# A change to a kernel

A Trainium2 kernel in raw Bass. Each change is traced through the code before it is run; then its result is given, and at the end why.

## The inputs

From the reference program:

~~~python
kernel_name = 'mk_macaron_d2_jaxref_r8_3252b5'
~~~

The reference program's inputs, by name, type and shape:

~~~text
L0_attn_x: float32 [16, 256, 128]
L0_attn_w_qkv: float32 [384, 128]
L0_attn_w_gated: float32 [128, 128]
L0_attn_w_proj: float32 [128, 128]
L0_attn_gn_weight: float32 [128]
L0_attn_gn_bias: float32 [128]
L0_ffn_rW1: float32 [128, 512]
L0_ffn_rb1: float32 [512]
L0_ffn_rW2: float32 [512, 512]
L0_ffn_rb2: float32 [512]
L0_ffn_rW3: float32 [512, 8]
L0_ffn_rb3: float32 [8]
L0_ffn_eW1: float32 [8, 128, 512]
L0_ffn_eb1: float32 [8, 512]
L0_ffn_eW2: float32 [8, 512, 128]
L0_ffn_eb2: float32 [8, 128]
L1_attn_w_qkv: float32 [384, 128]
L1_attn_w_proj: float32 [128, 128]
L1_attn_b_proj: float32 [128]
L1_ffn_wq: float32 [128, 128]
L1_ffn_wk: float32 [128, 128]
L1_ffn_wv: float32 [128, 128]
L1_ffn_wp: float32 [128, 128]
L1_ffn_wo: float32 [128, 128]
L1_ffn_ln1_g: float32 [128]
L1_ffn_ln1_b: float32 [128]
L1_ffn_ln2_g: float32 [128]
L1_ffn_ln2_b: float32 [128]
L1_ffn_sel_w: float32 [128, 32]
L1_ffn_keys: float32 [32, 128, 128]
L1_ffn_values: float32 [32, 128, 128]
~~~

## The kernel

This version passes the check below. Parts that the changes do not touch are left out, as marked.

~~~python
from contextlib import ExitStack
import numpy as np
import concourse.bass as bass
from concourse import mybir
F32 = mybir.dt.float32
F32R = mybir.dt.float32r
BF16 = mybir.dt.bfloat16
U32 = mybir.dt.uint32
I32 = mybir.dt.int32
ALU = mybir.AluOpType
ACT = mybir.ActivationFunctionType
AX = mybir.AxisListType
P = 128
B, T, C = 16, 256, 128
# ... lines 15 to 20 left out
FILL = 8
# ... lines 22 to 25 left out
QUARTET = 4
# ... lines 27 to 33 left out
RUNS = ((0, 3), (3, 2), (5, 1))
# ... lines 35 to 58 left out
def is_first(s, at=0):
    return isinstance(s, int) and s == at
def within(s, first, last):
    return not isinstance(s, int) or first <= s <= last
def before(item, n=1):
# ... lines 64 to 66 left out
def routed_ffn(nc, tag, x_sb, k, w):
    G, GT, NB = B // 2, 4, 4
    S = E0 * CAP
# ... lines 70 to 72 left out
    W = GT * P
    HR, KR = 4, 3
    x_g = x_sb[:, :, :].rearrange("p (g t) c -> p g t c", t=GT)
    with ExitStack() as ctx:
# ... lines 77 to 96 left out
        stack = [k.qs[:, n, :, :].rearrange("p h t -> p (h t)").bitcast(F32) for n in range(2)]
        turned = [half[:, 0:GT * NW * P].rearrange("p (t v c) -> p t v c", t=GT, v=NW) for half in stack]
# ... lines 99 to 146 left out
        zero, zero_set, zero_in = a.sb("zero", [P, FILL * C]), a.sem("zero_set"), a.sem("zero_in")
# ... lines 148 to 151 left out
        def _(sp):
            if w.load is not None:
                w.load_router(sp)
                w.load_rest(sp)
                w.load(sp)
# ... lines 157 to 159 left out
            for n in range(REGION // (2 * P * FILL)):
                sp.dma_start(region[n], zero[:, :]).then_inc(zero_in, 16)
# ... lines 162 to 386 left out
        def _(act):
# ... lines 388 to 449 left out
            if w.load is not None:
                nc.scalar.activation(w.rw1_hi[:, :], w.rw1[:, :], ACT.Copy).then_inc(w.router_hi_ready, 1)
            for s in range(G + 3):
                group, q, e = s - 1, (s - 2) // 2, 4 * (s % 2)
                route, given, expert, closed = s < G, 0 <= group < G, 2 <= s < G + 2, s >= 4 and s % 2 == 0
                if s == 0:
                    take_x(0)
                    act.wait_ge(w.router_loaded, w.router_count)
                    if w.load is not None:
# ... lines 459 to 511 left out
        def _(dve):
            def ln_measure(g):
                if g:
                    dve.wait_ge(xn_ready, g * GT)
                if w.load is not None and g == 0:
                    dve.wait_ge(k.x_first, 16)
                if w.load is not None and g == 1:
# ... lines 519 to 635 left out
            if w.load is not None:
# ... lines 637 to 639 left out
            if w.load is not None:
# ... lines 641 to 643 left out
            for s in range(G + 3):
                group, q, e = s - 1, (s - 2) // 2, 4 * (s % 2)
                route, given, expert, closed = s < G, 0 <= group < G, 2 <= s < G + 2, s >= 4 and s % 2 == 0
                if s == 0:
                    route_hidden(0, "h1", 1)
                    route_hidden(0, "h1", 3)
                    if w.load is not None:
# ... lines 651 to 680 left out
                else:
                    if closed:
                        residual(q - 1, 0)
                    if s == G + 2:
                        nc.vector.memset(stack[0][32:64, :], 0.0)
# ... lines 686 to 712 left out
                if s == 0:
                    dve.wait_ge(w.experts_loaded, w.experts_count)
                    if w.load is not None:
                        w.split_positions(dve)
        @block.gpsimd
        def _(pool):
# ... lines 719 to 742 left out
            nc.gpsimd.memset(zero[:, :], 0.0).then_inc(zero_set, 1)
# ... lines 744 to 748 left out
            for s in range(G + 1):
# ... lines 750 to 760 left out
                if s == 1 and w.load is not None:
# ... lines 762 to 766 left out
            if w.load is not None:
# ... lines 768 to 770 left out
            for n, (last, tile, rows) in enumerate((((G // 2 - 2, 1), stack[1], slice(32, 64)), ((G // 2 - 2, 1), stack[1], slice(64, ROWS)),
                                                    ((G // 2 - 1, 0), stack[0], slice(64, ROWS)))):
# ... lines 773 to 813 left out
STACKED = 16 * 2 * len(RUNS)
# ... lines 815 to 842 left out
def retention(nc, tag, x_sb, k, io):
# ... lines 844 to 846 left out
    with ExitStack() as ctx:
# ... lines 848 to 875 left out
        emptied.update(q=desk_turned, k=desk_turned)
        desk = Bench(a.ps("desk", [P, 2, 512]), a.sem("desk_filled"), emptied, order)
        (loaded, vm_zero, ln_stats, ln_aggr, ln_veps, ln_rstd, xn_ready, q_ready, k_ready, part0, rest0,
         part1, parts_ready, bounced, stacked, sd_filled, so_filled, masked, copied, av_done, y_stats, y_aggr, dm_ready,
         qv_ready, y_veps, y_rstd, ga_ready, nb_ready, yn_ready, gated_ready, x_done, gnw_ready) = [a.sem(n) for n in (
             "loaded vm_zero ln_stats ln_aggr ln_veps ln_rstd xn_ready q_ready k_ready part0 rest0 "
             "part1 parts_ready bounced stacked sd_filled so_filled masked copied av_done y_stats y_aggr dm_ready "
# ... lines 883 to 890 left out
        def _(sp):
# ... lines 892 to 895 left out
            for i in range(B):
# ... lines 897 to 902 left out
                if i:
                    sp.wait_ge(stacked, i * LANDED)
                for u, dst in enumerate((qs, ks)):
                    sp.dma_start(dst[0:USED, par, :, :].rearrange("s h t -> s (h t)"),
                                 scratch[par, u].rearrange("n (d h) t -> (n d) (h t)", h=H)).then_inc(stacked, 16)
            sp.wait_ge(stacked, B * LANDED)
        @block.tensor
        def _(pe):
            def scores(i, r, half):
                par, n = i % 2, (i * QUAD + r) * 2 + half
                if r == 0 and half == 0:
                    pe.wait_ge(stacked, (i + 1) * LANDED)
# ... lines 915 to 1236 left out
                    nc.gpsimd.tensor_tensor(qk[:, 1, :], kp[:, 0, :], kp[:, 1, :], ALU.add).then_inc(k_ready, 1)
            pool.wait_ge(k.loaded, k.loaded_count)
            normal(0)
            for s in range(LAST + 1):
                for n in range(NS):
                    small(s, n)
def head_at(hs):
    return (hs % QUAD) * QUAD + hs // QUAD
SLID = H // QUAD
OFFSETS, BAND = 2 * T, T + P - 1
def slides(hs):
    return hs % QUAD == 1
def slid_before(hs):
    return (hs + 2) // QUAD
class Distances:
    def __init__(self, nc, a, io):
        self.nc, self.io = nc, io
        self.ms = a.sb("ms", [ROWS, SLID, OFFSETS], BF16)
        self.scratch = nc.dram_tensor("ms_scratch", (3, P, OFFSETS), BF16, kind="Internal").ap()
        self.loaded, self.zeroed, self.made, self.split, self.bounced, self.stacked = [a.sem(n) for n in (
            "ms_loaded", "ms_zeroed", "ms_made", "ms_split", "ms_bounced", "ms_stacked")]
    def place(self, room):
        words = room.rearrange("p e c -> p (e c)")
        self.pe, self.wp = words[:, 0:OFFSETS], words[:, OFFSETS:OFFSETS + P]
        self.rest = words[:, 2 * OFFSETS:3 * OFFSETS]
        self.parts = words[:, 3 * OFFSETS:3 * OFFSETS + 3 * OFFSETS // 2].bitcast(BF16).rearrange("p (n m) -> p n m", n=3)
    def load(self, sp):
        sp.dma_start(self.pe, self.io["pex"]).then_inc(self.loaded, 16)
        sp.dma_start(self.wp, self.io["wpc"]).then_inc(self.loaded, 16)
    def zero(self, pool):
        for n, rows in enumerate((slice(32, 64), slice(64, ROWS))):
            self.nc.gpsimd.memset(self.ms[rows, :, :].rearrange("p a m -> p (a m)"), 0.0).then_inc(self.zeroed, 1)
            pool.wait_ge(self.zeroed, n + 1)
    def product(self, pe, bank):
        pe.wait_ge(self.loaded, 32)
        self.nc.tensor.matmul(bank, self.wp, self.pe, start=True, stop=True).then_inc(self.made, 1)
    def cut(self, dve, bank):
        nc = self.nc
        dve.wait_ge(self.made, 1)
        nc.vector.tensor_copy(self.parts[:, 0, :], bank).then_inc(self.split, 1)
        dve.wait_ge(self.split, 1)
        nc.vector.tensor_tensor(self.rest, bank, self.parts[:, 0, :], ALU.subtract).then_inc(self.split, 1)
        dve.wait_ge(self.split, 2)
# ... lines 1280 to 1295 stand in the diff
    w.small_loaded, w.small_count = a.sem("small_loaded"), 32
    w.wp_loaded, w.wp_split, w.wp_bounced, w.ws_stacked, w.ws_zeroed = [a.sem(n) for n in (
        "wp_loaded", "wp_split", "wp_bounced", "ws_stacked", "ws_zeroed")]
    scratch = nc.dram_tensor("wp_scratch", (6, P, C), BF16, kind="Internal").ap()
    def load(sp):
        sp.dma_start(w.wp[:, :, :], io["wp"]).then_inc(w.wp_loaded, 16)
        sp.dma_start(w.selw[:, :], io["selw"]).then_inc(w.small_loaded, 16)
        sp.dma_start(w.ln[:, :], io["ln"]).then_inc(w.small_loaded, 16)
        sp.wait_ge(w.wp_split, 4)
        sp.dma_start(scratch.rearrange("n c f -> c n f"), w.wp_parts[:, :, :, :].rearrange("c n u f -> c (n u) f"))\
            .then_inc(w.wp_bounced, 16)
        sp.wait_ge(w.wp_bounced, 16)
        sp.wait_ge(w.ws_zeroed, 2)
        for first, run in RUNS:
            for u in range(2):
                sp.dma_start(w.ws[first * HD:(first + run) * HD, u, :, :].rearrange("s h f -> s (h f)"),
                             slots_of(scratch[u], run, 2 * P * C, C)).then_inc(w.ws_stacked, 16)
        sp.wait_ge(w.small_loaded, w.small_count)
        sp.wait_ge(w.ws_stacked, STACKED)
    def split(dve):
        dve.wait_ge(w.wp_loaded, 16)
        nc.vector.tensor_copy(w.wp_parts[:, 0, :, :], w.wp[:, :, :]).then_inc(w.wp_split, 1)
        dve.wait_ge(w.wp_split, 1)
        nc.vector.tensor_tensor(w.wp_rest[:, :, :], w.wp[:, :, :], w.wp_parts[:, 0, :, :], ALU.subtract)\
            .then_inc(w.wp_split, 1)
        dve.wait_ge(w.wp_split, 2)
        nc.vector.tensor_copy(w.wp_parts[:, 1, :, :], w.wp_rest[:, :, :]).then_inc(w.wp_split, 1)
        dve.wait_ge(w.wp_split, 3)
        nc.vector.tensor_tensor(w.wp_parts[:, 2, :, :], w.wp_rest[:, :, :], w.wp_parts[:, 1, :, :], ALU.subtract)\
            .then_inc(w.wp_split, 1)
    w.load_positions, w.split_positions = load, split
def relative_ffn(nc, tag, x_sb, k, w, io, ahead=None, then=None, out=None):
    with ExitStack() as ctx:
        opening = Opening(nc, Pool_(nc, ctx, f"{tag}o"), k, w, io, None if out is None else w.room[:, 20:20 + 2 * TT, :])
        with ExitStack() as pair:
            lead = None
            if ahead is not None:
                lead = Lead(nc, Pool_(nc, pair, f"{tag}l"), f"{tag}l", x_sb, k, w, io, opening.src)
                ahead(lead, opening.kv)
            relative_attention(nc, f"{tag}a", x_sb, k, io, w, opening, lead)
        mixture(nc, f"{tag}m", x_sb, k, w, opening, then, out)
class Forerun:
    COUNT = 2
    QK, REST = (14, 27), (17, 29)
    def __init__(self, nc, a, tag, x_sb, k, io, room):
# ... lines 1341 to 1356 left out
        (self.loaded, self.wq_scaled, self.ln_stats, self.ln_aggr, self.ln_veps, self.ln_rstd, self.xn_ready, self.filled, self.taken,
         self.rest0, self.part1, self.parts_ready, self.bounced, self.stacked) = [a.sem(n) for n in (
             "loaded wq_scaled ln_stats ln_aggr ln_veps ln_rstd xn_ready filled taken rest0 part1 parts_ready bounced "
             "stacked").split()]
    def load(self, sp):
        sp.dma_start(self.wq[:, :, :], self.io["w5"].rearrange("p (n c) -> p n c", c=C)).then_inc(self.loaded, 16)
    def write(self, sp, i):
        if i:
            sp.wait_ge(self.stacked, i * LANDED)
        sp.wait_ge(self.parts_ready, i + 1)
        write_slots(sp, self.parts, self.scratch[i % 2], self.bounced)
    def read(self, sp, i):
        sp.wait_ge(self.bounced, (i + 1) * BOUNCED)
        for u, dst in enumerate((self.k.qs, self.k.ks)):
            sp.dma_start(dst[0:USED, i, :, :].rearrange("s h t -> s (h t)"),
                         self.scratch[i % 2, u].rearrange("n (d h) t -> (n d) (h t)", h=H)).then_inc(self.stacked, 16)
    def finish(self, sp):
        self.read(sp, 0)
        sp.wait_ge(self.stacked, LANDED)
# ... lines 1376 to 1460 left out
def plain_attention(nc, tag, x_sb, k, io, begun, lead, room):
# ... lines 1462 to 1468 left out
    with ExitStack() as ctx:
# ... lines 1470 to 1498 left out
        ln_stats, ln_aggr, ln_veps, ln_rstd, xn_ready, rest0, part1, parts_ready, bounced, stacked = (
            begun.ln_stats, begun.ln_aggr, begun.ln_veps, begun.ln_rstd, begun.xn_ready, begun.rest0, begun.part1,
            begun.parts_ready, begun.bounced, begun.stacked)
# ... lines 1502 to 1514 left out
        def at(s, n, slot, first=0):
# ... lines 1516 to 1521 left out
        def _(sp):
# ... lines 1523 to 1538 left out
            for s in range(MADE, B + 3):
# ... lines 1540 to 1543 left out
                if MADE <= s < B:
                    if s >= 1:
                        sp.wait_ge(stacked, s * LANDED)
# ... lines 1547 to 1551 left out
                    for u, dst in enumerate((queries(s), keys(s))):
                        sp.dma_start(dst[0:USED, :, :].rearrange("s h t -> s (h t)"),
                                     scratch[s % 2, u].rearrange("n (d h) t -> (n d) (h t)", h=H)).then_inc(stacked, 16)
                if s == MADE:
                    lead.load(sp)
# ... lines 1557 to 1561 left out
            sp.wait_ge(stacked, B * LANDED)
            for half in range(2):
                sp.wait_ge(moved[half], B * MOVED)
            sp.wait_ge(lead.stacked, LANDED)
        @block.tensor
        def _(pe):
            def scores(i, n):
                r, jj, t = n // QUAD, n // 2 % 2, n % 2
                g = i * NS + n
                if n == 0:
                    pe.wait_ge(stacked, (i + 1) * LANDED)
# ... lines 1573 to 1961 left out
class Lead:
    def __init__(self, nc, a, tag, x_sb, k, w, io, src):
# ... lines 1964 to 1975 left out
        (self.loaded, self.wq_scaled, self.vm_zero, self.pe_split, self.ln_stats, self.ln_aggr, self.ln_veps, self.ln_rstd,
         self.ln_minus, self.ln_shift, self.src_ready, self.xn_ready, self.part1, self.rest1, self.part2, self.parts_ready, self.bounced, self.stacked, self.passed, self.wo_halved) = [
             a.sem(n) for n in (
                 "loaded wq_scaled vm_zero pe_split ln_stats ln_aggr ln_veps ln_rstd ln_minus ln_shift src_ready xn_ready "
                 "part1 rest1 part2 parts_ready bounced stacked passed wo_halved").split()]
# ... lines 1981 to 1983 left out
    def load(self, sp):
        io = self.io
        sp.dma_start(self.wq[:, :, :], io["w4"].rearrange("p (n c) -> p n c", c=C)).then_inc(self.loaded, 16)
        sp.dma_start(self.wo[:, :], io["w4p"]).then_inc(self.loaded, 16)
        sp.dma_start(self.yn[:, :], io["pe"]).then_inc(self.loaded, 16)
        sp.dma_start(self.turn[:, :, :], io["turn"]).then_inc(self.loaded, 16)
    def write(self, sp, i):
        if i >= 1:
            sp.wait_ge(self.stacked, i * LANDED)
# ... lines 1993 to 1995 left out
    def read(self, sp, i):
        sp.wait_ge(self.bounced, (i + 1) * BOUNCED)
        for u, dst in enumerate((self.k.qs, self.k.ks)):
            sp.dma_start(dst[0:USED, self.buffer(i), :, :].rearrange("s h t -> s (h t)"),
                         self.scratch[i % 2, u].rearrange("n (d h) t -> (n d) (h t)", h=H)).then_inc(self.stacked, 16)
# ... lines 2001 to 2022 left out
    def root(self, pool, i):
# ... lines 2024 to 2037 left out
        nc.gpsimd.tensor_tensor(self.nb[:, :, :], self.minus[:, :].unsqueeze(1).to_broadcast([P, 2, TT]), self.rstd[:, :, :], ALU.mult)\
            .then_inc(self.ln_shift, 1)
    def normal_tokens(self, act, i):
        act.wait_ge(self.ln_shift, i + 1)
# ... lines 2042 to 2044 left out
    def normal_twice(self, act, i):
        act.wait_ge(self.ln_shift, i + 1)
        for t in range(TT):
            self.nc.scalar.activation(self.xn[:, t, :], self.x_b[:, i, t, :], ACT.Identity, scale=self.rstd[:, 1, t:t + 1],
                                      bias=self.nb[:, 1, t:t + 1]).then_inc(self.xn_ready, 1)
    def turn_tokens(self, pe, i, bank):
        for t in range(TT):
            mm = self.nc.tensor.transpose(bank[:, t * P:(t + 1) * P], self.xn[:, t, :], self.k.ident)
        return mm
    def project_heads(self, pe, i, bank):
        if i == 0:
            pe.wait_ge(self.loaded, self.loads)
            pe.wait_ge(self.wq_scaled, 1)
        for u in range(2):
            mm = self.nc.tensor.matmul(bank[:, u * T:(u + 1) * T], self.wq[:, u, :], self.xt[:, :], start=True, stop=True)
        return mm
    def project_values(self, pe, i, bank):
        for t in range(TT):
            mm = self.nc.tensor.matmul(bank[:, t * P:(t + 1) * P], self.xt[:, t * P:(t + 1) * P], self.wq[:, 2, :], start=True,
                                       stop=True)
        return mm
    def take_tokens(self, act, i, bank):
        if i == 0:
            act.wait_ge(self.w.small_loaded, self.w.small_count)
        return self.nc.scalar.activation(self.xt[:, :], bank[:, 0:T], ACT.Identity, scale=self.w.ln[:, 0:1], bias=self.w.ln[:, 1:2])
    def take_heads(self, act, i, bank):
        if i >= 2:
            act.wait_ge(self.bounced, (i - 1) * BOUNCED)
        self.nc.scalar.activation(self.parts[:, i % 2, 0, :, :], bank.rearrange("p (u t) -> p u t", u=2), ACT.Copy)\
            .then_inc(self.part1, 1)
    def take_values(self, act, i, bank):
        if i == 0:
            act.wait_ge(self.vm_zero, 1)
        for t in range(TT):
            last = self.nc.scalar.activation(heads_of((self.vm, i % 2, t)),
                                             bank[:, t * P:(t + 1) * P].rearrange("p (j r d) -> p r j d", r=QUAD, d=HD), ACT.Copy)
        return last
    def rest_of_heads(self, dve, i, bank):
        dve.wait_ge(self.part1, i + 1)
        if i:
            dve.wait_ge(self.parts_ready, i)
        return self.nc.vector.tensor_tensor(self.rest[:, :, :], bank.rearrange("p (u t) -> p u t", u=2),
                                            self.parts[:, i % 2, 0, :, :], ALU.subtract)
    def second_part(self, act, i):
        self.nc.scalar.activation(self.parts[:, i % 2, 1, :, :], self.rest[:, :, :], ACT.Copy).then_inc(self.part2, 1)
    def third_part(self, eng, i):
        eng.wait_ge(self.part2, i + 1)
        eng.tensor_tensor(self.parts[:, i % 2, 2, :, :], self.rest[:, :, :], self.parts[:, i % 2, 1, :, :],
# ... lines 2093 to 2099 stand in the diff
        self.nc, self.k, self.w, self.io, self.a = nc, k, w, io, a
        groups, room = (B - SENT) // TT, w.room
        last = a.sb("last", [P, TT * T])[:, :] if last is None else last[:, :, :].rearrange("p n c -> p (n c)")
        self.x2d = [room[:, 8 + n * 2 * TT:8 + (n + 1) * 2 * TT, :].rearrange("p n c -> p (n c)") for n in range(groups - 1)] + [last]
        self.gates = [room[:, 16 + n, :].rearrange("p (n e) -> p n e", e=E1) for n in range(groups)]
        self.left = room[:, 16 + groups, 0:TT * E1].rearrange("p (t e) -> p t e", e=E1)
        self.kv = a.sb("kv", [P, 2, E1, P])
        self.src = a.sb("src", [P, B, TT, C])
        self.xr = self.src[:, :, :, :].rearrange("p b t c -> p (b t) c").rearrange("p (r n) c -> p r n c", n=QUARTET)
        self.x_in, self.rows = [a.sem(f"x_in{n}") for n in range(self.XB)], {}
        self.x2, self.x2s = a.sb("x2", [P, self.X2B, TT, C]), a.sb("x2s", [P, T])
        self.s1, self.nb = a.sb("s1", [P, TT, C]), a.sb("nb", [P, TT])
        self.stats, self.mv = a.sb("stats", [P, TT, 6]), a.sb("mv", [P, TT, 2])
        self.veps, self.rstd = a.sb("veps", [P, TT]), a.sb("rstd", [P, TT])
        self.sel, self.best = a.sb("sel", [P, TT, E1]), a.sb("best", [P, TT, 8])
        self.half, self.row = w.half, w.row
        self.index, self.number = a.sb("index", [P, TT, 8], U32), a.sb("number", [P, TT, TOPK])
        self.one = a.sb("one", [P, TT, TOPK, E1])
        self.masks = a.sb("masks", [P, TT + 2, E1], BF16)
        self.mask = self.masks[:, 1:TT + 1, :]
        self.offs = a.sb("offs", [P, E1], BF16)
        self.over, self.count = a.sb("over", [E1, SHARE // P]), a.sb("count", [E1, 1])
        self.spread, self.ends = a.sb("spread", [E1, P], BF16), a.sb("ends", [E1, 2 * E1], BF16)
        self.passed, self.width = a.sb("passed", [P, E1]), a.sb("width", [P, E1])
        self.pair, self.table = a.sb("pair", [P, 2]), a.sb("table", [1, 2 * P], I32)
        self.spare = a.sb("spare", [P, 2])
        (self.s1_stats, self.s1_aggr, self.s1_veps, self.s1_rstd, self.s1_minus, self.s1_shift, self.x2_ready, self.gate_step,
         self.sums_ready, self.offs_ready, self.row_ready, self.table_step, self.table_turn,
         self.table_ready, self.keys_in, self.values_in, self.gates_ready) = [a.sem(n) for n in (
             "s1_stats s1_aggr s1_veps s1_rstd s1_minus s1_shift x2_ready gate_step sums_ready offs_ready row_ready "
             "table_step table_turn table_ready keys_in values_in gates_ready").split()]
        self.sent = [a.sem(f"sent{n}") for n in range(self.X2B)]
    def registers(self, eng, name, r, part):
        held = [eng.alloc_register(f"{self.a.tag}_{name}{r}_{n}") for n in range(2 * QUARTET)]
        eng.load(held, self.table[0:1, part * P + r * QUARTET:part * P + (r + 2) * QUARTET])
        last = REGION - P if part == 0 else (E1 - 1) * P
        return [eng.snap(reg, donate=True, min_val=0, max_val=last) for reg in held]
    def all_sent(self, eng, batches):
        for n in range(self.X2B):
            eng.wait_ge(self.sent[n], len(range(n, batches, self.X2B)) * self.DISPATCHED)
    def load(self, sp, r):
        if r % 2 == 0:
            both = self.registers(sp, "row", r, 0)
            self.rows[r], self.rows[r + 1] = both[:QUARTET], both[QUARTET:]
        for n in range(QUARTET):
            sp.dma_start(self.xr[:, r % self.XB, n, :], self.w.slots[bass.ds(self.rows[r][n], P), :]).then_inc(self.x_in[r % self.XB], 16)
# ... lines 2146 to 2266 left out
    def place_rows(self, dve, i):
        with self.nc.allow_low_precision(reason="a sum with one term that is not zero, a whole number"):
# ... lines 2269 to 2313 left out
def relative_attention(nc, tag, x_sb, k, io, w, opening, lead=None):
# ... lines 2315 to 2319 left out
    far = w.far
    with ExitStack() as ctx:
        a = Pool_(nc, ctx, tag)
        if lead is None:
            far.place(opening.kv[:, 0, :, :])
        led, lead = lead is not None, lead or Lead(nc, a, f"{tag}l", x_sb, k, w, io, opening.src)
        xt, src, vm, yn, turn, pe_hi, pe_lo, wo = (lead.xt, lead.src, lead.vm, lead.yn, lead.turn, lead.pe_hi, lead.pe_lo, lead.wo)
        stacked, vm_zero, pe_split = lead.stacked, lead.vm_zero, lead.pe_split
# ... lines 2328 to 2358 left out
        START = 2 if led else 0
        MADE = 5 if led else 0
# ... lines 2361 to 2364 left out
        def relating(it, n, ahead=AHEAD):
# ... lines 2366 to 2373 left out
            return e[0] < B - 1
        def nth_slid(b, hs):
            return b[0] * SLID + hs // QUAD
        def nth_plain(b, hs):
            return b[0] * PLAIN + hs - slid_before(hs)
        def nth_unit(b, hs):
            return b[0] * UNITS + hs + slid_before(hs)
        def emptied(eng, n):
            if n < 2:
                if n == 0 and not led:
                    eng.wait_ge(far.split, 4)
                return
            i, at = divmod(n - 2, UNITS)
            hs = at - (at + 3) // (QUAD + 1)
            if at % (QUAD + 1) == 2:
                eng.wait_ge(ur_moved, i * SLID + hs // QUAD + 1)
            else:
                eng.wait_ge(ur_turned, i * H + hs + 1)
        def placed(it):
            return it[0] - 5 if 0 <= it[0] - 5 < SENT else None
        def run(step, ahead):
            if led:
                for n in range(NR):
                    ahead((1, 1), n)
            for s in range(START, Pipeline.LAST + 1):
                step((s, s % 2))
        @block.sync
        def _(sp):
            def shift(i, hs):
                if not 0 <= i < B:
                    return
                e = nth_slid((i, i % 2), hs)
                u, turn_ = e % 2, e // 2
                sp.wait_ge(ur_turned, i * H + hs + 1)
                sp.wait_ge(ur_moved, e + 1)
                if turn_:
                    sp.wait_ge(slid_in[u], 16 * turn_)
                sp.dma_start(slide[u].rearrange("t p j -> p t j")[:, :, 0:BAND], band[:, u, :, :]).then_inc(band_out[u], 16)
                sp.wait_ge(band_out[u], 16 * (turn_ + 1))
                if turn_:
                    old, last = divmod(e - 2, SLID)
                    sp.wait_ge(nm_ready, old * NR + last * QUAD + 2)
                whole = slide[u]
# ... lines 2417 to 2424 stand in the diff
                i = s - 1
                if (1 if led else 0) <= i < B:
                    if i >= 2:
# ... lines 2428 to 2440 stand in the diff
            opening.all_sent(sp, SENT)
            sp.wait_ge(opening.table_ready, 1)
            for r in range(opening.EARLY // 2):
                opening.load(sp, r)
            sp.wait_ge(sr.emptied, sr.done((B - 1, (B - 1) % 2), 13))
            sp.wait_ge(rr_lo_ready, B * PLAIN)
            opening.fetch(sp, 1)
            for r in range(opening.EARLY // 2, opening.EARLY):
                opening.load(sp, r)
        @block.tensor
        def _(pe):
            if led:
                pe.sem_inc(desk.filled, MADE)
            def fill(it, name):
                pe.wait_ge(desk.emptied, desk.nth(it, name))
                return desk.bank(it, name)
            def relate(b, hs):
                if hs == 0:
                    pe.wait_ge(stacked, b[0] * LANDED + LANDED)
                n, h = nth_unit(b, hs), head_at(hs)
                emptied(pe, n)
                for u in range(2):
                    mm = nc.tensor.matmul(ur_ps[:, n % 2, u * T:(u + 1) * T], w.ws[:, u, h, :], qs[0:ROWS, lead.buffer(b[0]), h, :],
                                          start=True, stop=True)
                mm.then_inc(ur_filled, 1)
            def reach(b, hs, t):
                if nth_slid(b, hs) == 0 and t == 0 and not led:
                    pe.wait_ge(far.stacked, 16 * len(RUNS))
                n, first = nth_unit(b, hs) + t, P * (TT - 1 - t)
                emptied(pe, n)
                nc.tensor.matmul(ur_ps[:, n % 2, 0:BAND], qs[0:ROWS, lead.buffer(b[0]), head_at(hs), t * P:(t + 1) * P],
                                 far.ms[:, hs // QUAD, first:first + BAND], start=True, stop=True).then_inc(ur_filled, 1)
            def scores(b, n):
                r, jj, t = n // QUAD, n // 2 % 2, n % 2
                pe.wait_ge(sr.emptied, sr.nth(b, n))
                if t == 0:
                    pe.wait_ge(rr_lo_ready, nth_plain(b, n + 2))
                for x in range(2):
                    h = (2 * jj + x) * QUAD + r
                    out = sr.bank(b, n)[:, x * T:(x + 1) * T]
                    alone = slides(n - t + x)
                    mm = nc.tensor.matmul(out, qs[0:ROWS, lead.buffer(b[0]), h, t * P:(t + 1) * P], ks[0:ROWS, lead.buffer(b[0]), h, :],
                                          start=True, stop=alone)
# ... lines 2484 to 2512 left out
            def small(it, n):
# ... lines 2514 to 2523 left out
                if n == VALUES - 1 and e:
                    out = fill(it, "o")
                    pe.wait_ge(yn_ready, e[0] + 1)
                    if is_first(e[0]):
# ... lines 2528 to 2541 left out
                if n == 11 and it[0] == 0 and not led:
                    far.product(pe, ur_ps[:, 0, :])
# ... lines 2544 to 2561 left out
            def step(it):
                if attend(it) and is_first(attend(it)[0]):
# ... lines 2564 to 2591 left out
        def _(act):
# ... lines 2593 to 2613 left out
            def small(it, n):
# ... lines 2615 to 2626 left out
                if n == 0 and p and led and p[0] == 1:
# ... lines 2628 to 2672 left out
            act.wait_ge(w.small_loaded, w.small_count)
            run(step, rounded)
        @block.vector
        def _(dve):
            dve.sem_inc(tr[0].emptied, 1)
            def maxima(b, n):
                dve.wait_ge(sr.filled, sr.nth(b, n))
                t, hs = n % 2, n - n % 2 + 1
                if slides(hs):
                    e = nth_slid(b, hs)
                    nc.vector.tensor_reduce(nm[:, n % SB, 0:1], sr.bank(b, n)[:, 0:T], AX.X, ALU.max, negate=True)
                    if t == 0:
                        dve.wait_ge(slid_in[e % 2], 16 * (e // 2 + 1))
                    nc.vector.tensor_tensor_reduce(minus[:, n % SB, :], sr.bank(b, n)[:, T:2 * T], slid[:, e % 2, t, :], -1.0, 3.0e38,
                                                   ALU.add, ALU.min, accum_out=nm[:, n % SB, 1:2]).then_inc(nm_ready, 1)
                    return
                nc.vector.tensor_reduce(nm[:, n % SB, :], sr.bank(b, n).rearrange("p (x s) -> p x s", x=2), AX.X,
                                        ALU.max, negate=True).then_inc(nm_ready, 1)
            def rotate(b, hs):
                n, o = nth_unit(b, hs), nth_plain(b, hs)
                dve.wait_ge(ur_filled, n + 1)
                if o >= 2:
                    dve.wait_ge(rr_ready, o - 1)
                nc.vector.tensor_tensor(tmp[:, o % 2, :, :], ur_ps[:, n % 2, :].rearrange("p (u t) -> p u t", u=2),
                                        turn[:, :, :], ALU.mult).then_inc(ur_turned, 1)
            def move_band(b, hs):
                e, n = nth_slid(b, hs), nth_unit(b, hs)
                dve.wait_ge(ur_filled, n + 1)
                if e >= 2:
                    dve.wait_ge(band_out[e % 2], 16 * (e // 2))
                nc.vector.tensor_copy(band[:, e % 2, 0, :], ur_ps[:, n % 2, 0:BAND]).then_inc(ur_turned, 1)
            GATES = {5: opening.gate_inverse, 6: opening.gate_best, 9: opening.gate_index, 10: opening.gate_number, 12: opening.gate_one,
                     14: opening.gate_mask}
            KEPT = {5: opening.gate_inverse, 6: opening.gate_best, 9: opening.gate_left, 10: opening.gate_kept}
            PLACES = {5: opening.sum_masks, 8: opening.place_rows}
            def small(it, n):
                b, p, e = new(it), prep(it), finish(it)
                if n == 1 and placed(it) is not None:
                    dve.wait_ge(desk.filled, desk.nth(it, "count"))
                    opening.place_chosen(dve, placed(it), desk.bank(it, "count")).then_inc(desk.emptied, 1)
                if b and n == 11:
                    lead.rest_of_heads(dve, b[0], desk.bank(it, "qk")).then_inc(desk.emptied, 1)
                if led and p and n == 1 and p[0] == 1:
# ... lines 2716 to 2722 stand in the diff
                    if n == 8:
                        dve.wait_ge(desk.emptied, desk.done(it, "count"))
                    if n in PLACES:
                        PLACES[n](dve, i)
                if n in GATES and 0 <= it[0] - 4 < SENT:
                    GATES[n](dve, it[0] - 4)
                if n in KEPT and SENT <= it[0] - 4 < B - 1:
                    KEPT[n](dve, it[0] - 4)
                if it[0] == B + 1 and n == 1:
                    dve.wait_ge(desk.filled, desk.nth(it, "counts"))
                    opening.sort_over(dve, desk.bank(it, "counts")).then_inc(desk.emptied, 1)
                if it[0] == B + 1 and n == 3:
                    dve.wait_ge(desk.emptied, desk.done(it, "counts"))
                    opening.sort_tiles(dve)
                if it[0] == B + 1 and n == 4:
                    opening.sort_spread(dve)
                if it[0] == B + 1 and n == 8:
                    dve.wait_ge(desk.filled, desk.nth(it, "ends"))
                    opening.sort_passed(dve, desk.bank(it, "ends")).then_inc(desk.emptied, 1)
                if it[0] == B + 1 and n == 9:
                    dve.wait_ge(desk.emptied, desk.done(it, "ends"))
                    opening.sort_first(dve)
                if it[0] == B + 1 and n == 10:
                    opening.sort_rows(dve)
                if it[0] == B + 1 and n == 11:
                    dve.wait_ge(desk.filled, desk.nth(it, "table"))
                    opening.sort_table(dve, desk.bank(it, "table")).then_inc(desk.emptied, 1)
                    dve.wait_ge(desk.emptied, desk.done(it, "table"))
                    dve.sem_inc(opening.table_ready, 1)
                if e:
                    i, par = e
                    if n == 1:
                        dve.wait_ge(sr.emptied, sr.done(e, NR - 1))
                        if i:
                            dve.wait_ge(rz8_ready, i)
                        nc.vector.reciprocal(rz[:, :, :], zs[:, par, :, :]).then_inc(rz_ready, 1)
                    if n == VALUES - 3:
                        dve.wait_ge(av_done, (i + 1) * QUAD)
                        dve.wait_ge(desk.emptied, desk.done(it, "rz"))
                        nc.vector.tensor_tensor(yn[:, :], y_ps[:, 0:T], rzb[:, :], ALU.mult).then_inc(yn_ready, 1)
                    if n == 6:
                        dve.wait_ge(desk.filled, desk.nth(it, "o"))
                        if i:
# ... lines 2766 to 2780 left out
                if b:
                    if n == AT["ln"]:
                        lead.measure_tokens(dve, b[0])
                        if is_first(b[0]):
                            lead.scale(dve)
                    if n == 8 and is_first(b[0]):
                        dve.wait_ge(lead.ln_shift, 1)
# ... lines 2788 to 2797 left out
                    if attend(it):
                        maxima(attend(it), n)
                    b, m = turning(it, n)
                    if b is not None and not acts(m):
                        take_turned(dve, b, m, nc.vector.tensor_copy)
                    small(it, n)
            dve.wait_ge(k.loaded, k.loaded_count)
            opening.scale_offsets(dve)
            run(step, rotated)
        @block.gpsimd
        def _(pool):
            def add_forms(b, hs):
                o = nth_plain(b, hs)
                if o >= RAW:
                    pool.wait_ge(rr_lo_ready, o - RAW + 1)
                pool.wait_ge(ur_turned, b[0] * H + hs + 1)
                nc.gpsimd.tensor_tensor(rr[:, o % RAW, :], tmp[:, o % 2, 0, :], tmp[:, o % 2, 1, :], ALU.add)\
                    .then_inc(rr_ready, 1)
            def rest_of_terms(b, hs):
                o = nth_plain(b, hs)
                pool.wait_ge(rr_hi_ready, o + 1)
                nc.gpsimd.tensor_tensor(rr_lo[:, o % RRS, :], rr[:, o % RAW, :], rr_hi[:, o % RRS, :], ALU.subtract)\
                    .then_inc(rr_lo_ready, 1)
            def small(it, n):
                b, p, e = new(it), prep(it), finish(it)
                last = it[0] - 4
                if n == 2 and 0 <= last < B - 1:
                    pool.wait_ge(desk.emptied, desk.done((it[0] - 1, (it[0] - 1) % 2), "sel"))
                    opening.gate_sum(nc.gpsimd, last)
                if e and n == 7 and kept(e):
                    opening.root(pool, e[0])
                if e and n == 13:
                    pool.wait_ge(opening.s1_aggr, e[0] + 1)
                    nc.gpsimd.tensor_tensor(x_b[:, e[0], :, :], x_b[:, e[0], :, :], s1[:, :, :], ALU.add).then_inc(x_moved, 1)
                if n in (12, 14) and placed(it) is not None:
                    opening.send(pool, placed(it), (n - 12) // 2)
                if n in range(0, 12, 2) and 0 <= it[0] - 6 < SENT:
                    opening.send(pool, it[0] - 6, n // 2 + 2)
                if e and n == 1:
                    pool.wait_ge(rz_ready, e[0] + 1)
                    if e[0]:
                        pool.wait_ge(yn_ready, e[0])
                    nc.gpsimd.tensor_copy(rz8[:, :, :, :], rz[:, :, :].unsqueeze(3).to_broadcast([P, TT, H, HD]))\
                        .then_inc(rz8_ready, 1)
# ... lines 2842 to 2847 stand in the diff
                    add_forms(b, hs)
                b, hs = relating(it, n, AHEAD - 2)
# ... lines 2850 to 2861 stand in the diff
    ROUNDS = TILES // QUARTET
    XB, YB, W = opening.XB, 6, QUARTET * P
    LATE = B - 1
    NT = SENT * TT
    GROUP = W // P
    GROUPS = (B * TT - NT) // GROUP
    N = GROUPS * E1
    HB, KB, OUT_LAG, KEYS = 2, 3, 2, 3
    with ExitStack() as ctx:
        a = Pool_(nc, ctx, tag)
        a.sems, opening.a.sems = opening.a.sems, []
        xr, y = opening.xr, a.sb("y", [P, YB, QUARTET, C])
        xt, h = a.sb("xt", [P, 2, W]), a.sb("h", [P, 2, W])
        staged = a.sb("staged", [P, KEYS, QUARTET, P])
        back = a.sb("back", [P, GB, TOPK, C])
        gt, expert = a.sb("gt", [PARTS * E1, GROUPS, W], BF16), a.sb("expert", [PARTS * E1, E1], BF16)
        high, middle = a.sb("high", [P, GROUP, E1], BF16), a.sb("middle", [P, GROUP, E1], BF16)
        rest, parts = a.sb("rest", [P, GROUP, E1]), a.sb("parts", [P, GROUPS, GROUP, PARTS * E1])
        kept, gate, yt = a.sb("kept", [P, KB, W]), a.sb("gate", [P, KB, W]), a.sb("yt", [P, W])
        x_ps, h_ps, t_ps, y_ps = [a.ps(n, [P, 512]) for n in ("x_ps", "h_ps", "t_ps", "y_ps")]
        side, first = a.ps("side", [P, 512]), a.ps("first", [P, 512])
        spare = a.ps("spare", [P, 2, 512])
        kept_ps, gate_ps, sum_ps = [spare[:, 0, :], spare[:, 1, :]], [x_ps[:, :], side[:, :]], [first[:, :], y_ps[:, :]]
        turned_ps, hidden_ps, output_ps = [x_ps[:, :], spare[:, 0, :]], [h_ps[:, :], spare[:, 1, :]], [y_ps[:, :], first[:, :]]
        (x_turned, xt_ready, h_made, h_ready, keys_staged, y_made, y_ready, side_filled, side_taken, mixed,
         gate_split, gate_made, gate_ready, kept_made, kept_ready, kept_used, sum_ready, sum_turned, finished, stored) = [a.sem(n) for n in (
            "x_turned xt_ready h_made h_ready keys_staged y_made y_ready side_filled side_taken "
            "mixed gate_split gate_made gate_ready kept_made kept_ready kept_used sum_ready sum_turned finished stored").split()]
        x_in, registers, all_sent = opening.x_in, opening.registers, opening.all_sent
        y_out = [a.sem(f"y_out{n}") for n in range(YB)]
        fetched = [a.sem(f"fetched{n}") for n in range(GB)]
        block = ctx.enter_context(nc.Block())
        TURN, SELECT, GATES = 1, 2, 3
        TURNS = {9: 0, 12: 1}
        SPLITS = {6: 0, 9: 1}
        MIXED = [16 * i // 3 + 11 for i in range(SENT)]
        OWN, rows = ROUNDS - XB + 2, {}
        x_t = x_sb[:, :, :]
        def store(eng, r):
            if r % 2 == 0:
                both = registers(eng, "out", r, 0)
                rows[r], rows[r + 1] = both[:QUARTET], both[QUARTET:]
            eng.wait_ge(y_ready, r + 1)
# ... lines 2905 to 2907 left out
        def _(sp):
            if then is not None:
                then.load(sp)
# ... lines 2911 to 2916 left out
            for r in range(opening.EARLY, ROUNDS):
                if r >= XB:
                    sp.wait_ge(x_turned, r - XB + 1)
                opening.load(sp, r)
# ... lines 2921 to 2938 left out
        def _(pe):
            experts = {}
            def turn_x(r):
                pe.wait_ge(x_in[r % XB], 16 * QUARTET * (r // XB + 1))
                if r >= 2:
                    pe.wait_ge(xt_ready, r - 1)
                for n in range(QUARTET):
                    mm = nc.tensor.transpose(turned_ps[r % 2][:, n * P:(n + 1) * P], xr[:, r % XB, n, :], k.ident)
# ... lines 2947 to 3197 left out
    at = 2 * P + CAP + 2 * E0 + E1
# ... lines 3199 to 3210 left out
def load_x(nc, k, x, x_sb, w):
    with ExitStack() as ctx:
        a = Pool_(nc, ctx, "load")
# ... lines 3214 to 3233 left out
def layer0_weights(nc, a, io, w):
# ... lines 3235 to 3257 left out
    def load(sp):
        for dst, src in ((w.ew1[:, :, :], io["eW1"]), (w.eb1[:, :, :], io["eb1"]), (w.eb2[:, :], io["eb2"]),
                         (w.ew2[:, :, :, :], io["eW2"])):
            sp.dma_start(dst, src).then_inc(w.experts_loaded, 16)
        sp.wait_ge(w.router_loaded, w.router_count)
        sp.wait_ge(w.experts_loaded, w.experts_count)
    w.load, w.load_layer1, w.load_router = load, load_layer1, load_router
    return w
def program(nc, io, stages=(1, 2, 3, 4, 5, 6)):
    with ExitStack() as ctx:
# ... lines 3268 to 3274 left out
        with ExitStack() as layer:
            layer0_weights(nc, Pool_(nc, layer, "l0"), io, w)
            load_x(nc, k, io["x"], x_sb, w)
            if 1 in stages:
                routed_ffn(nc, "f1", x_sb, k, w)
                w.load, w.cleared = None, 1
# ... lines 3281 to 3284 left out
        with ExitStack() as early:
# ... lines 3286 to 3288 left out
            w.far = Distances(nc, b, io)
# ... lines 3290 to 3293 left out
def shape_tables():
# ... lines 3295 to 3306 left out
    rope = np.stack([np.cos(freq) * scale, np.sin(freq) * scale * sign, np.cos(freq) / scale,
# ... lines 3308 to 3317 left out
    far = w[:, None] * np.arange(1 - T, T + 1)[None, :]
    pex = np.concatenate([np.sin(far), np.cos(far)], 0)
    turn = np.stack([np.tile(np.cos(ang), (2, 1)), np.concatenate([np.sin(ang), -np.sin(ang)], 0)], 1)
    f = lambda v: np.ascontiguousarray(v, np.float32)
    return {"cst": f(cst), "rope": f(rope), "causal": f(causal), "group": f(group), "pe": f(pe), "pex": f(pex), "turn": f(turn), "pick": f(i[:, None] % (H // 2) == np.arange(H // 2)[None, :])}
def layouts(v):
# ... lines 3324 to 3330 left out
    out = {
# ... lines 3332 to 3344 left out
        "wp": np.stack([v["L1_ffn_wp"].T[dh], np.roll(v["L1_ffn_wp"], C // 2, 0).T[dh]], 1),
        "wpc": v["L1_ffn_wp"][:, dh],
        "ln": np.stack([v["L1_ffn_ln1_g"], v["L1_ffn_ln1_b"], v["L1_ffn_ln2_g"], v["L1_ffn_ln2_b"]], 1),
# ... lines 3348 to 3351 left out
def kernel(**inputs):
# ... lines 3353 to 3356 left out
    for name, a in {**layouts(inputs), **shape_tables()}.items():
        arrays[f"in_{name}"] = np.ascontiguousarray(a)
        io[name] = nc.dram_tensor(f"in_{name}", a.shape, mybir.dt.from_np(a.dtype), kind="ExternalInput").ap()
    io["out"] = nc.dram_tensor("out", (B, T, C), F32, kind="ExternalOutput").ap()
    program(nc, io)
    return _run(nc, [arrays], core_ids=[0]).results[0]["out"]
~~~

## The check

Each version is built for the chip and then run in the instruction-level simulator with its race detector on. The run must end, and the outputs must be finite and agree with the reference within bounds. A version can fail by a data race, a semaphore race, a deadlock, NaN or inf, wrong values, a read of memory that it has not written, or a refusal by the build. The simulator fills memory that was never written with NaN and refuses most reads of bytes that still belong to an earlier tile.

## Change 1, to the kernel above

~~~diff
--- before.py
+++ after.py
@@ -1280,16 +1280,16 @@
         nc.vector.tensor_copy(self.parts[:, 1, :], self.rest).then_inc(self.split, 1)
         dve.wait_ge(self.split, 3)
         nc.vector.tensor_tensor(self.parts[:, 2, :], self.rest, self.parts[:, 1, :], ALU.subtract).then_inc(self.split, 1)
-    def stack(self, sp):
+    def bounce(self, sp):
         sp.wait_ge(self.split, 4)
         sp.dma_start(self.scratch.rearrange("n c m -> c n m"), self.parts[:, :, :]).then_inc(self.bounced, 16)
+    def stack(self, sp):
         sp.wait_ge(self.bounced, 16)
         sp.wait_ge(self.zeroed, 2)
         for first, run in RUNS:
             part = self.scratch[0]
             rows = bass.AP(part.tensor, part.offset + QUAD * OFFSETS, [[P * OFFSETS, run], [H * OFFSETS, HD], [1, SLID * OFFSETS]])
             sp.dma_start(self.ms[first * HD:(first + run) * HD, :, :].rearrange("s a m -> s (a m)"), rows).then_inc(self.stacked, 16)
-        sp.wait_ge(self.stacked, 16 * len(RUNS))
 def positions_weights(nc, a, io, w):
     w.selw, w.ln = a.sb("selw", [P, E1]), a.sb("ln", [P, 4])
     w.ws = a.sb("ws", [ROWS, 2, H, C], BF16)
@@ -2093,7 +2093,7 @@
                                      ALU.subtract).then_inc(self.parts_ready, 1)
 class Opening:
     X2B = 4
-    XB, EARLY = 8, 2
+    XB, EARLY = 8, 4
     STEPS = 7
     DISPATCHED = 16 * TT * TOPK
     def __init__(self, nc, a, k, w, io, last=None):
@@ -2417,8 +2417,8 @@
                 sp.dma_start(slid[:, u, :, :], bass.AP(whole.tensor, whole.offset + P - 1, [[BAND, P], [P * (BAND + 1), TT], [1, T]]))\
                     .then_inc(slid_in[u], 16)
             if not led:
+                lead.load(sp)
                 far.load(sp)
-                lead.load(sp)
             for s in range(1 if led else 0, B + 2):
                 if led and s == 2:
                     lead.write(sp, 1)
@@ -2428,13 +2428,15 @@
                         sp.wait_ge(sr.filled, (i - 1) * H)
                         sp.sem_inc(lead.passed, 1)
                     lead.read(sp, i)
+                    if i == 0:
+                        far.stack(sp)
                 shift(s - 2, 9)
                 shift(s - 2, 13)
                 shift(s - 1, 1)
                 if (2 if led else 0) <= s < B:
                     lead.write(sp, s)
                 if s == 0 and not led:
-                    far.stack(sp)
+                    far.bounce(sp)
                 shift(s - 1, 5)
             sp.wait_ge(stacked, B * LANDED)
             opening.fetch(sp, 0)
@@ -2716,7 +2718,7 @@
                     lead.third_part(nc.vector, 1)
                 if b and n == 14:
                     lead.third_part(nc.vector, b[0])
-                if n == 12 and it[0] == 0 and not led:
+                if n == 15 and it[0] == 0 and not led:
                     far.cut(dve, ur_ps[:, 0, :])
                 i = placed(it)
                 if i is not None:
@@ -2842,6 +2844,9 @@
                 if b:
                     if n == AT["ln"]:
                         lead.root(pool, b[0])
+                        if is_first(b[0]):
+                            pool.wait_ge(lead.ln_shift, 1)
+                            far.zero(pool)
             def shared(it, n):
                 b, hs = relating(it, n)
                 if b is not None and not slides(hs):
@@ -2850,12 +2855,12 @@
                 if b is not None and not slides(hs):
                     rest_of_terms(b, hs)
             def step(it):
+                if it[0] == B + 2:
+                    nc.gpsimd.drain()
                 for n in range(NR):
                     shared(it, n)
                     small(it, n)
             pool.wait_ge(k.loaded, k.loaded_count)
-            if not led:
-                far.zero(pool)
             run(step, shared)
 def mixture(nc, tag, x_sb, k, w, opening, then=None, out=None):
     GB = 8
~~~

### Trace

1. The hunks in the diff's order.
- `Distances`: `stack` is split into `bounce` (wait `split` 4, DMA `parts` to `scratch`) and `stack` (wait `bounced` 16 and `zeroed` 2, three DMAs into `ms`). The closing SP wait on `stacked` 48 goes.
- `Opening.EARLY` goes from 2 to 4. This touches `xr`/`src`, `x_in[0..3]` and SP registers.
- SP prologue: `lead.load` now comes before `far.load`.
- SP loop: `far.stack` runs at s=1 after `lead.read(sp, 0)`, and `far.bounce` takes its place at s=0.
- DVE: `far.cut` on `ur_ps[:, 0, :]` moves from n=12 to n=15 of step 0.
- Pool: `far.zero` moves from before `run` into the "ln" slot of the first batch, behind a wait on `lead.ln_shift` 1.
- Pool: a `drain` is added at step B+2, and the old `far.zero` call is removed.

2. Does some other caller of `far.stack` miss the new `bounce`? The printed calls of `load`, `product`, `cut`, `bounce`, `stack` and `zero` either stand under `not led` or are reached only for batch 0. `far.place` runs only `if lead is None`. `w.far` is created once in `program`, outside `relative_ffn`, so an unled call fills `ms` and a led call reuses it. Lines inside `plain_attention` and `program` are left out, but that arrangement needs no second `stack`. Nothing printed calls it elsewhere.

3. SP order when not led. At s=0, i=-1 and every `shift` returns. `lead.write(sp, 0)` waits for `parts_ready` 1, and `far.bounce` waits for `split` 4. At s=1, i=0: `lead.read(sp, 0)` waits for `BOUNCED`, then `stack` waits for `bounced` 16 and `zeroed` 2, then `shift(0, 1)` and `lead.write(sp, 1)` follow. The producer of `split` is DVE at n=15 of step 0, just after `third_part` at n=14 gives `parts_ready`. So SP's two waits at s=0 are met in the same order as DVE issues them.

4. Could DVE block before n=15 on something that needs `split` 4? PE's `emptied` for unit 0 does `eng.wait_ge(far.split, 4)`, so the first `relate` waits for the cut. DVE's `rotate(b, 0)` waits for `ur_filled` 1, which that `relate` gives. If `rotate` of batch 0 were issued in step 0 at n<=15, DVE would hang, because within a slot the rotation may come before `small`. The body of `relating` is left out. However, `run` for a led block calls `ahead((1, 1), n)` for the NR slots and then starts at step 2. Step 0 is never walked there, yet every unit of batch 0 must still be made. So units of batch 0 belong to step 1 or later, and n=15 of step 0 precedes them. The cycle does not form.

5. The bank under `cut`. PE writes `ur_ps[:, 0, :]` in `far.product` at n=11 of step 0, and `cut` waits for `made` 1. DVE's first copy and its subtraction read the bank. The next PE write into bank 0 is unit 0, behind `split` 4, which comes after both reads. Unit 1 uses bank 1 and follows unit 0 in PE order. The later slot widens the interval, but no writer enters it. Closed.

6. The `parts` and `scratch` path. `parts` lies in `opening.kv[:, 0]`. `cut` writes it with four chained increments, and `bounce` reads it after `split` 4. `stack` waits for the full 16 before reading DRAM. The Trainium skill's DMA page says a DMA that reads what another wrote must wait on the first one's completion semaphore; `sp.wait_ge(self.bounced, 16)` does that. The first later writer of `kv[:, 0]` on SP is plausibly `opening.fetch`, issued after the loop and so after that wait. `far.load` still posts 32 on its own semaphore, so its order against `lead.load` alters no count.

7. The removed wait on `stacked`. Who now orders `ms` writes before reads? `reach` reads `far.ms` on PE. Its first call has `nth_slid(b, hs) == 0 and t == 0 and not led`, and does `pe.wait_ge(far.stacked, 16 * len(RUNS))`, 48 for the three DMAs, a full count that no partial sum can meet. Later `reach` calls follow it in PE order. In a led call this wait is absent, but PE of the earlier block has already passed 48. At s=1 SP reaches `shift(0, 1)` without the DMAs complete; it touches `band` and `slide`, not `ms`.

8. `far.zero` in the Pool slot. Is it reached exactly once, and before SP's wait can lock it out? `is_first(b[0])` needs batch 0; unled this is the first batch's step, and a led block starts at step 2, so it is skipped. `root` ends with `.then_inc(self.ln_shift, 1)`, so waiting for `ln_shift` 1 waits on Pool's own earlier instruction, which depends on the DVE statistics and not on `ms`. The two memsets cover rows 32:64 and 64:ROWS with waits 1 and 2. SP's `zeroed` 2 comes only at s=1, and the three DMAs overwrite after it. DVE at n=8 also waits for `ln_shift` 1, which Pool posts before the memsets. No cycle, and each memset operand is the same as in the passing call.

9. `EARLY` 4. The first loop now loads r=0 and r=1, the second r=2 and r=3; the mixture starts at r=4. `r % 2 == 0` allocates registers at r=0 and r=2, and r=1 and r=3 take the other half from `self.rows`. Every round is loaded once, into `xr[:, 0..3]`, with `x_in[0..3]` each at 64, which `turn_x` expects as `16 * QUARTET * (r // XB + 1)`. The attention part holds 16 row registers instead of 8, while the count over both parts is unchanged.

10. Does an early load overwrite live `src`? A round is four tiles of C, which is two batches at TT=2. So r=0,1 covers batches 0 to 3 and r=2,3 batches 4 to 7. SENT is defined in lines left out, but `sum_ps` has two entries, and the room indices fit two groups: one `x2d` at 8, gates from 16, `left` at 18 below the slice passed as `last` at 20. That gives SENT = 16 - 4 = 12. SP waits `opening.all_sent(sp, SENT)` first, so batches 0 to 11 have been finished, gated and sent, each of which follows any use of their `src` as residual. All eight overwritten batches are below 12. The loads read slots filled by those sends, and the row table is behind `table_ready` 1. The remaining readers of `src` stand in left-out lines; none printed reads batches 0 to 7 later.

11. `nc.gpsimd.drain()` at step B+2. A drain waits for the engine to go idle, as the PSUM page describes; it has no operand. Instructions ahead of it in the Pool queue have already had their waits placed, and none printed needs a later Pool instruction. It is neutral for correctness.

12. Weighing. No fault is established. The riskiest accesses are the earlier writes into `src` by rounds 1 to 3, closed by `opening.all_sent(sp, SENT)`, and PE's reads of `ms` without SP's old wait, closed by `pe.wait_ge(far.stacked, 16 * len(RUNS))`. What could still fail is an unseen reader of `src`, seen as a data race. The forecast is a pass.

Verdict before the run: it passes the check (chance of passing: 80 in 100).

### Result

The version passed the check.

## Why change 1 passed

A near version failed with a data race:

~~~text
RaceCondition: Serialization hazard (Pool instruction with Q7 core 2 writing SBUF partitions 32-47 then Pool instruction with Q7 core 0 writing SBUF partitions 32-47): the earlier instruction is Pool instruction #336 and engine Pool is only synchronized with Pool instructions through #335 when the current instruction issues; two Q7 cores both reading, or both writing, the same 16 SBUF partitions at the same time can corrupt data and hang the Pool engine (seen on trn2 hardware). Make the Pool engine wait for the earlier instruction's completion before it issues the current one.
Earlier instruction:
[cut]
~~~

From that version to this one:

~~~diff
--- before.py
+++ after.py
@@ -2846,4 +2846,5 @@
                         lead.root(pool, b[0])
                         if is_first(b[0]):
+                            pool.wait_ge(lead.ln_shift, 1)
                             far.zero(pool)
             def shared(it, n):
~~~

The riskiest place is the new position of `far.zero(pool)`, directly behind `lead.root(pool, b[0])` on the Pool engine. `root` ends with a `tensor_tensor` into `self.nb[:, :, :]`, which spans all partitions from 0, so Q7 core 2 writes partitions 32-47. The first memset of `zero` writes `self.ms[rows, :, :]` with `slice(32, 64)`. It starts at partition 32, so core 0 writes 32-47.

The buffers differ, but the partitions are the same. The deciding rule comes from the message: two cores both writing the same 16 partitions need a completion wait between the instructions. The GPSIMD page supports the background, since it says consecutive Pool instructions are not a barrier between cores.

`pool.wait_ge(lead.ln_shift, 1)` supplies that wait, because the `tensor_tensor` carries `.then_inc(self.ln_shift, 1)`. The near version lacks only that line. Its message names core 2, then core 0, both writing 32-47; Pool instruction #336 is likely that `tensor_tensor`, as the message is cut. The second memset is guarded by `pool.wait_ge(self.zeroed, n + 1)` inside `zero`.

Before the change, `far.zero` stood before `run(step, shared)`, away from `root`.

On a chip. No chip run of this version is shown, and a pass in the simulator leaves that open.

The trace in hindsight. The forecast was right, but step 8, which covers the deciding line, closes deadlock, the single call and the order before the three DMAs, but not this hazard. It notes that the wait is on "Pool's own earlier instruction" and never asks why: `nb` and the row-32 memset put cores 2 and 0 on partitions 32-47. Step 4 infers the start of batch 0's units without the body of `relating`; step 10 infers SENT = 12 from `sum_ps` and room indices and leans on unseen readers of `src`. The pass shows that this run met no deadlock at the cut and no race on early loads. Step 12 ranks other accesses as riskiest and omits the one that the near version broke.

To carry over. When a Pool instruction on operands starting at a nonzero partition is moved behind one starting at 0, map both to Q7 cores from their own start partitions, and check for a completion wait if different cores write the same 16 partitions, even in different buffers.
